# A change to a kernel

A Trainium2 kernel in Tile. Each change is traced through the code before it is run; then its result is given, and at the end why.

## The inputs

From the reference program:

~~~python
kernel_name = 'mk_prb_d1_jaxref_r4_58ec1c'
~~~

The reference program's inputs, by name, type and shape:

~~~text
L0_attn_inputs_q: float32 [16, 512, 256]
L0_attn_Wq: float32 [256, 256]
L0_attn_bq: float32 [256]
L0_attn_Wk: float32 [256, 256]
L0_attn_bk: float32 [256]
L0_attn_Wv: float32 [256, 256]
L0_attn_bv: float32 [256]
L0_attn_Wo: float32 [256, 256]
L0_attn_bo: float32 [256]
L0_ffn_w_in: float32 [1024, 256]
L0_ffn_w_out: float32 [256, 512]
L0_ffn_w1: float32 [1024, 256]
L0_ffn_w2: float32 [8, 256, 512]
L0_ffn_wg: float32 [2, 256]
L0_ffn_we: float32 [8, 256]
L0_ffn_gb: float32 [2]
L0_ffn_eb: float32 [8]
~~~

## The kernel

This version passes the check below.

~~~python
import itertools
from contextlib import ExitStack, nullcontext
import concourse.bass as bass
import concourse.tile as tile
from concourse import mybir
from concourse._compat import with_exitstack
from concourse.bass import ts
from concourse.masks import make_identity
FP = mybir.dt.float32
AF = mybir.ActivationFunctionType
ALU = mybir.AluOpType
AX = mybir.AxisListType
P = 128
LN_EPS = 1e-5
ATT_EPS = 1e-6
@with_exitstack
def block_kernel(
    ctx: ExitStack,
    tc: tile.TileContext,
    x: bass.AP,
    wq: bass.AP,
    wk: bass.AP,
    wv: bass.AP,
    wo: bass.AP,
    bq: bass.AP,
    bk: bass.AP,
    bv: bass.AP,
    bo: bass.AP,
    w_in: bass.AP,
    w1: bass.AP,
    w_out: bass.AP,
    w2: bass.AP,
    wg: bass.AP,
    we: bass.AP,
    gb: bass.AP,
    eb: bass.AP,
    out: bass.AP,
):
    nc = tc.nc
    B, S, D = x.shape
    G = wg.shape[1]
    E = we.shape[1]
    EG = E // G
    HID = w_out.shape[0]
    DH = 16
    KD = D // P
    KH = HID // P
    NT = S // P
    assert G == 2 and EG == 4 and D == 256 and S == 512
    PAIRS = [(g * EG + i, g * EG + i + d) for g in range(G) for d in range(1, EG) for i in range(EG - d)]
    NP = len(PAIRS)
    GP = NP // G
    TT = B * NT
    TILES = TT + NP - 1
    LINE = [0, 1, 2, 3, 0, 2, 1, 3]
    SPOT = [0, 1, 2, 4, 6, 3]
    NL = len(LINE)
    BASE = D + 2
    ROW = HID + BASE
    SURE, STEP = 67, 4
    AHEAD = 3
    TG = 8
    TR = 5
    assert TT % TG == 0
    const = ctx.enter_context(tc.tile_pool(name="const", bufs=1))
    wp = ctx.enter_context(tc.tile_pool(name="weights", bufs=1))
    keep = ctx.enter_context(tc.tile_pool(name="keep", bufs=1))
    work = ctx.enter_context(tc.tile_pool(name="work", bufs=2))
    one = ctx.enter_context(tc.tile_pool(name="one", bufs=1))
    small = ctx.enter_context(tc.tile_pool(name="small", bufs=2))
    dram = ctx.enter_context(tc.tile_pool(name="dram", bufs=1, space=bass.MemoryType.DRAM))
    ps_mm = ctx.enter_context(tc.tile_pool(name="ps_mm", bufs=6, space=bass.MemoryType.PSUM))
    ps_y = ctx.enter_context(tc.tile_pool(name="ps_y", bufs=2, space=bass.MemoryType.PSUM))
    h_d = dram.tile([TT * P, ROW], FP, name="h_d")
    xn_d = [dram.tile([S, D], FP, name=f"xn_d_{i}") for i in range(2)]
    q_d = [dram.tile([S, D], FP, name=f"q_d_{i}") for i in range(2)]
    out_rows = out.rearrange("b s d -> (b s) d")
    x_all, kk_all, qq_all, xn_all = (
        keep.tile([P, 2, NT, D], FP, name=f"{n}_all") for n in ("x", "kk", "qq", "xn")
    )
    hs_all = keep.tile([P, KH, S], FP, name="hs_all")
    def load_x(b, pieces=1):
        xt = x_all[:, b % 2]
        n = NT // pieces
        for i in range(pieces):
            nc.sync.dma_start(
                out=xt[:, ts(i, n), :], in_=x[b, ts(i, n * P), :].rearrange("(t p) d -> p t d", p=P)
            )
        return xt
    Q = 32
    NQ = P // Q
    def by_quadrant(a):
        return a.rearrange("p (q c i) -> p c q i", q=NQ, i=Q)
    eps_sb = const.tile([P, 1], FP)
    nc.gpsimd.memset(eps_sb, LN_EPS)
    ident = const.tile([P, P], FP)
    make_identity(nc, ident)
    root = const.tile([P, 1], FP)
    nc.scalar.activation(root, eps_sb, AF.Sqrt)
    xs = {0: load_x(0, NT)}
    KR = D + E + G
    wkr_sb = wp.tile([P, KD, KR], FP)
    nc.scalar.dma_start(out=wkr_sb[:, :, 0:D], in_=wk.rearrange("(p c) f -> p c f", p=P))
    nc.gpsimd.dma_start(out=wkr_sb[:, :, D : D + E], in_=we.rearrange("(p c) e -> p c e", p=P))
    nc.gpsimd.dma_start(out=wkr_sb[:, :, D + E : KR], in_=wg.rearrange("(p c) e -> p c e", p=P))
    wq_sb = wp.tile([P, KD, D], FP)
    nc.scalar.dma_start(out=wq_sb, in_=wq.rearrange("(p c) f -> p c f", p=P))
    bkr_sb = const.tile([P, KR], FP)
    nc.gpsimd.dma_start(out=bkr_sb[:, 0:D], in_=bk.partition_broadcast(P))
    nc.gpsimd.dma_start(out=bkr_sb[:, D : D + E], in_=eb.partition_broadcast(P))
    nc.gpsimd.dma_start(out=bkr_sb[:, D + E : KR], in_=gb.partition_broadcast(P))
    bq_sb = const.tile([P, D], FP)
    nc.gpsimd.dma_start(out=bq_sb, in_=bq.partition_broadcast(P))
    bv_sb = const.tile([P, KD], FP)
    for q in range(NQ):
        nc.gpsimd.dma_start(
            out=bv_sb[ts(q, Q)], in_=bv[ts(q, KD * Q)].rearrange("(c i) -> i c", i=Q)
        )
    bo_sb = const.tile([P, D], FP)
    nc.gpsimd.dma_start(out=bo_sb, in_=bo.partition_broadcast(P))
    if B > 1:
        xs[1] = load_x(1)
    w1_sb = wp.tile([P, KD, 2 * HID], FP)
    nc.sync.dma_start(out=w1_sb, in_=w1.rearrange("(p c) f -> p c f", p=P))
    win_sb = wp.tile([P, KD, 2 * HID], FP)
    nc.sync.dma_start(out=win_sb, in_=w_in.rearrange("(p c) f -> p c f", p=P))
    wv_sb = wp.tile([P, KD, D], FP)
    for k in range(KD):
        for c in range(KD):
            nc.sync.dma_start(
                out=wv_sb[:, k, ts(c, P)].rearrange("p (q i) -> p q i", i=Q), in_=by_quadrant(wv[ts(k, P), :])[:, c]
            )
    wo_sb = wp.tile([P, KD, D], FP)
    for q in range(NQ):
        nc.sync.dma_start(
            out=wo_sb[ts(q, Q)], in_=wo[ts(q, KD * Q), :].rearrange("(c i) d -> i c d", i=Q)
        )
    wout_sb = wp.tile([P, KH, D], FP)
    nc.sync.dma_start(out=wout_sb, in_=w_out.rearrange("(c p) d -> p c d", p=P))
    w2_sb = wp.tile([P, KH, G * NL * D], FP)
    def load_expert(i):
        W = HID // NQ
        for q in range(NQ):
            tc.keep_in_program_order(nc.sync.dma_start(
                out=w2_sb[ts(q, Q), :, ts(i, D)],
                in_=w2[ts(q, W), i // NL * EG + LINE[i % NL], :].rearrange("(c j) d -> j c d", j=Q),
            ))
    ones = const.tile([P, P], FP)
    nc.gpsimd.memset(ones, 1.0)
    headmask = const.tile([P, P], FP)
    nc.gpsimd.affine_select(
        out=headmask, in_=ones, pattern=[[-DH, P // DH], [0, DH]],
        compare_op=ALU.is_ge, fill=0.0, base=0, channel_multiplier=1,
    )
    nc.gpsimd.affine_select(
        out=headmask, in_=headmask, pattern=[[DH, P // DH], [0, DH]],
        compare_op=ALU.is_ge, fill=0.0, base=DH - 1, channel_multiplier=-1,
    )
    before = const.tile([P, P], FP)
    nc.gpsimd.affine_select(
        out=before, in_=ones, pattern=[[1, P]],
        compare_op=ALU.is_gt, fill=0.0, base=0, channel_multiplier=-1,
    )
    place = const.tile([P, NT * G, EG], FP)
    for j in range(EG):
        nc.gpsimd.memset(place[:, :, j : j + 1], float(j))
    BF = mybir.dt.bfloat16
    count = const.tile([P, P], BF)
    nc.gpsimd.iota(count, pattern=[[1, P]], base=0, channel_multiplier=0,
                   allow_small_or_imprecise_dtypes=True)
    number = const.tile([P, TT], BF)
    nc.gpsimd.iota(number, pattern=[[1, TT]], base=1, channel_multiplier=0,
                   allow_small_or_imprecise_dtypes=True)
    row = const.tile([P, 1], FP)
    nc.gpsimd.iota(row, pattern=[[0, 1]], base=0, channel_multiplier=1,
                   allow_small_or_imprecise_dtypes=True)
    first_slot = const.tile([P, TR], FP)
    nc.gpsimd.iota(first_slot, pattern=[[P, TR]], base=0, channel_multiplier=TR * P,
                   allow_small_or_imprecise_dtypes=True)
    steps = const.tile([P, NP], FP)
    spots = [(g * NL + i) * D for g in range(G) for i in SPOT]
    for c in range(NP):
        nc.gpsimd.memset(steps[:, c : c + 1], float(spots[c] - (spots[c - 1] if c else 0)))
    hot = keep.tile([P, TT, NP], BF)
    ahead_of = keep.tile([P, TT + 1, NP], BF)
    nc.gpsimd.memset(ahead_of[:, 0, :], 0.0)
    last_xn, last_copy = [], []
    def turn(to, rows, tag, b, parts):
        blocks = work.tile([P, S // Q, KD * Q], FP, tag="blocks", name=f"{tag}_{b}")
        for q in range(NQ):
            nc.sync.dma_start(
                out=blocks[ts(q, Q)],
                in_=rows[:, ts(q, KD * Q)].rearrange("(n j) m -> j n m", j=Q),
            )
        def place():
            return nc.vector.transpose(
                to.rearrange("p c (n j) -> p n c j", j=Q),
                blocks.rearrange(f"p n {parts} -> p n c i", i=Q),
            )
        return place
    def normalize(b):
        xt = xs[b]
        st = small.tile([P, NT, 6], FP, tag="st", name=f"st_{b}")
        mv = small.tile([P, NT, 2], FP, tag="mv", name=f"mv_{b}")
        sd = small.tile([P, NT], FP, tag="sd", name=f"sd_{b}")
        rs = small.tile([P, NT], FP, tag="rs", name=f"rs_{b}")
        xn = xn_all[:, b % 2]
        n = 1 if b == 0 else NT
        made = []
        for g in range(0, NT, n):
            with tc.issue_after(last_xn[-1].ins) if last_xn else nullcontext():
                for t in range(g, g + n):
                    nc.vector.bn_stats(out=st[:, t, :], in_=xt[:, t, :])
            for t in range(g, g + n):
                nc.vector.bn_aggr(out=mv[:, t, :], in_=st[:, t, :])
            with tc.issue_after(last_copy[-1].ins) if last_copy else nullcontext():
                nc.scalar.activation(sd[:, g : g + n], mv[:, g : g + n, 1], AF.Sqrt, bias=eps_sb)
            nc.vector.reciprocal(rs[:, g : g + n], sd[:, g : g + n])
            for t in range(g, g + n):
                made.append(nc.vector.tensor_scalar(
                    xn[:, t, :], xt[:, t, :], mv[:, t, 0:1], rs[:, t : t + 1],
                    ALU.subtract, ALU.mult,
                ))
        last_xn[:] = made[-1:]
        xnT = work.tile([P, KD, S], FP, tag="xnT", name=f"xnT_{b}")
        if b < 2:
            for t in range(NT):
                pt = ps_mm.tile([P, KD, P], FP, tag="mm", name=f"pt_{b}_{t}")
                for c in range(KD):
                    nc.tensor.transpose(
                        pt[:, c, :], xn[:, t, :].rearrange("p (m c) -> p c m", c=KD)[:, c], ident
                    )
                last_copy.append(nc.scalar.copy(xnT[:, :, ts(t, P)], pt))
            return xn, xnT, None
        last_copy.clear()
        nc.sync.dma_start(out=xn_d[b % 2].rearrange("(t p) d -> p t d", p=P), in_=xn)
        return xn, xnT, turn(xnT, xn_d[b % 2], "xb", b, "(i c)")
    def residual(b):
        res = work.tile([P, NT, BASE], FP, tag="res", name=f"res_{b}")
        nc.gpsimd.tensor_tensor(
            res[:, :, 0:D], xs.pop(b), bo_sb.unsqueeze(1).to_broadcast([P, NT, D]), ALU.add
        )
        return res
    def feature_map(b, y, tag):
        low = one.tile([P, NT, D], FP, tag="low", name=f"{tag}_{b}")
        nc.vector.tensor_scalar(low, y, 0.0, None, ALU.min)
        nc.scalar.activation(low, low, AF.Exp)
        nc.vector.scalar_tensor_tensor(y, y, 0.0, low, ALU.max, ALU.add)
    def project(b, xnT):
        kk = kk_all[:, b % 2]
        qq = qq_all[:, b % 2]
        lg = small.tile([P, NT, E + G], FP, tag="lg", name=f"lg_{b}")
        for t in range(NT):
            pk = ps_mm.tile([P, KR], FP, tag="mm", name=f"pk_{b}_{t}")
            for k in range(KD):
                nc.tensor.matmul(
                    pk, lhsT=xnT[:, k, ts(t, P)], rhs=wkr_sb[:, k, :],
                    start=(k == 0), stop=(k == KD - 1),
                )
            nc.vector.tensor_tensor(kk[:, t, :], pk[:, 0:D], bkr_sb[:, 0:D], ALU.add)
            nc.vector.tensor_tensor(lg[:, t, :], pk[:, D:KR], bkr_sb[:, D:KR], ALU.add)
        feature_map(b, kk, "km")
        for t2 in range(0, NT, 2):
            pq = ps_mm.tile([P, 2, D], FP, tag="mm", name=f"pq_{b}_{t2}")
            for t in (0, 1):
                for k in range(KD):
                    nc.tensor.matmul(
                        pq[:, t, :], lhsT=xnT[:, k, ts(t2 + t, P)], rhs=wq_sb[:, k, :],
                        start=(k == 0), stop=(k == KD - 1),
                    )
            nc.vector.tensor_tensor(
                qq[:, t2 : t2 + 2, :], pq, bq_sb.unsqueeze(1).to_broadcast([P, 2, D]), ALU.add
            )
        feature_map(b, qq, "qm")
        return qq, kk, lg
    def route(b, lg, res):
        def tl(n, tag):
            return small.tile([P, NT, n], FP, tag=tag, name=f"{tag}_{b}")
        def grouped(a):
            return a.rearrange("p t (g e) -> p t g e", g=G)
        def spread(a):
            return a.unsqueeze(3).to_broadcast([P, NT, G, EG])
        mx = tl(G + 1, "mx")
        nc.vector.tensor_reduce(mx[:, :, 0:G], grouped(lg[:, :, 0:E]), AX.X, ALU.max)
        nc.vector.tensor_reduce(mx[:, :, G : G + 1], lg[:, :, E : E + G], AX.X, ALU.max)
        ex = tl(E + G, "ex")
        nc.vector.tensor_tensor(
            grouped(ex[:, :, 0:E]), grouped(lg[:, :, 0:E]), spread(mx[:, :, 0:G]), ALU.subtract
        )
        nc.vector.tensor_tensor(
            ex[:, :, E : E + G], lg[:, :, E : E + G],
            mx[:, :, G : G + 1].to_broadcast([P, NT, G]), ALU.subtract,
        )
        nc.scalar.activation(ex, ex, AF.Exp)
        sm = tl(G + 1, "sm")
        nc.vector.tensor_reduce(sm[:, :, 0:G], grouped(ex[:, :, 0:E]), AX.X, ALU.add)
        nc.vector.tensor_reduce(sm[:, :, G : G + 1], ex[:, :, E : E + G], AX.X, ALU.add)
        nc.vector.reciprocal(sm, sm)
        gm = tl(G, "gm")
        e0, e1 = ex[:, :, E : E + 1], ex[:, :, E + 1 : E + 2]
        nc.vector.tensor_tensor(gm[:, :, 0:1], e0, e1, ALU.is_ge)
        nc.vector.tensor_tensor(gm[:, :, 1:2], e0, e1, ALU.is_lt)
        pe = tl(E, "pe")
        nc.vector.tensor_tensor(
            grouped(pe), grouped(ex[:, :, 0:E]), spread(sm[:, :, 0:G]), ALU.mult
        )
        pf = pe.rearrange("p t (g e) -> p (t g) e", g=G)
        wins = small.tile([P, NT * G, EG], FP, tag="wins", name=f"wins_{b}")
        beats = small.tile([P, NT * G, EG - 1], FP, tag="beats", name=f"beats_{b}")
        nc.gpsimd.tensor_copy(wins, place)
        for s in range(1, EG):
            n = EG - s
            nc.vector.tensor_tensor(beats[:, :, 0:n], pf[:, :, 0:n], pf[:, :, s:EG], ALU.is_ge)
            nc.vector.tensor_tensor(wins[:, :, 0:n], wins[:, :, 0:n], beats[:, :, 0:n], ALU.add)
            nc.vector.tensor_tensor(
                wins[:, :, s:EG], wins[:, :, s:EG], beats[:, :, 0:n], ALU.subtract
            )
        sel = small.tile([P, NT * G, EG], FP, tag="sel", name=f"sel_{b}")
        nc.vector.scalar_tensor_tensor(
            sel, wins, EG - 2.5, gm.rearrange("p t g -> p (t g)").unsqueeze(2).to_broadcast([P, NT * G, EG]),
            ALU.is_ge, ALU.mult,
        )
        nc.vector.tensor_tensor(
            pe, pe, sm[:, :, G : G + 1].to_broadcast([P, NT, E]), ALU.mult
        )
        mine = hot[:, ts(b, NT), :]
        marks = mine.rearrange("p t (g c) -> p (t g) c", g=G)
        parts = small.tile([P, 2, NT * G, GP], FP, tag="parts", name=f"parts_{b}")
        c = 0
        for d in range(1, EG):
            n = EG - d
            nc.vector.tensor_tensor(
                marks[:, :, c : c + n], sel[:, :, 0:n], sel[:, :, d:EG], ALU.mult
            )
            i, j = (0, 1) if d < EG - 1 else (1, 0)
            nc.vector.tensor_tensor(
                parts[:, i, :, c : c + n], marks[:, :, c : c + n], pf[:, :, 0:n], ALU.mult
            )
            nc.vector.tensor_tensor(
                parts[:, j, :, c : c + n], marks[:, :, c : c + n], pf[:, :, d:EG], ALU.mult
            )
            c += n
        for i in range(2):
            nc.vector.tensor_reduce(
                res[:, :, D + i : D + i + 1],
                parts[:, i].rearrange("p (t g) c -> p t (g c)", g=G), AX.X, ALU.add,
            )
        for t in range(b * NT, (b + 1) * NT):
            nc.gpsimd.tensor_tensor(ahead_of[:, t + 1, :], ahead_of[:, t, :], hot[:, t, :], ALU.add)
    def between(b, n):
        if b + 2 >= B:
            for _ in range(n or 0):
                next(steps_of_order)
    def hidden_rows(b, xnT, then):
        for t in range(NT):
            halves = []
            for half in range(2):
                ph = ps_mm.tile([P, HID], FP, tag="mm", name=f"phr_{b}_{t}_{half}")
                for k in range(KD):
                    nc.tensor.matmul(
                        ph, lhsT=xnT[:, k, ts(t, P)], rhs=w1_sb[:, k, ts(half, HID)],
                        start=(k == 0), stop=(k == KD - 1),
                    )
                halves.append(ph)
            sa = work.tile([P, HID], FP, tag="sa", name=f"sa_hr_{b}_{t}")
            nc.scalar.activation(sa, halves[0], AF.Silu)
            hr = work.tile([P, HID], FP, tag="hr", name=f"hr_{b}_{t}", bufs=3)
            nc.vector.tensor_tensor(hr, halves[1], sa, ALU.mult)
            nc.sync.dma_start(out=h_d[ts(b * NT + t, P), 0:HID], in_=hr)
            between(b, then(t))
    def hidden(b, xnT):
        h = hs_all
        made = []
        for f in range(KH):
            halves = []
            for half in range(2):
                ph = ps_mm.tile([P, S], FP, tag="mm", name=f"phs_{b}_{f}_{half}")
                for k in range(KD):
                    nc.tensor.matmul(
                        ph, lhsT=win_sb[:, k, ts(half * KH + f, P)], rhs=xnT[:, k, :],
                        start=(k == 0), stop=(k == KD - 1),
                    )
                halves.append(ph)
            sa = work.tile([P, S], FP, tag="sa", name=f"sa_hs_{b}_{f}")
            made.append((
                nc.scalar.activation(sa, halves[0], AF.Silu),
                nc.vector.tensor_tensor(h[:, f, :], halves[1], sa, ALU.mult),
            ))
        return h, made
    def key_sum(b, kk):
        k2 = one.tile([P, 2, D], FP, tag="k2", name=f"k2_{b}")
        nc.gpsimd.tensor_tensor(k2, kk[:, 0:2, :], kk[:, 2:4, :], ALU.add)
        nc.gpsimd.tensor_tensor(k2[:, 0, :], k2[:, 0, :], k2[:, 1, :], ALU.add)
        pks = ps_mm.tile([P, D], FP, tag="mm", name=f"pks_{b}")
        nc.tensor.matmul(pks, lhsT=ones, rhs=k2[:, 0, :], start=True, stop=True)
        ksb = work.tile([P, D], FP, tag="ksb", name=f"ksb_{b}")
        nc.vector.tensor_copy(ksb, pks)
        return ksb
    def summarize(b, xn, kk):
        pxk = ps_mm.tile([P, KD, D], FP, tag="mm", name=f"pxk_{b}")
        for c in range(KD):
            for t in range(NT):
                nc.tensor.matmul(
                    pxk[:, c, :], lhsT=xn[:, t, ts(c, P)], rhs=kk[:, t, :],
                    start=(t == 0), stop=(t == NT - 1),
                )
        xk = one.tile([P, KD, D], FP, tag="xk", name=f"xk_{b}")
        nc.scalar.copy(xk, pxk)
        return xk
    def mix(b, xk, ksb):
        pvk = ps_mm.tile([P, KD, P], FP, tag="mm", name=f"pvk_{b}")
        for c in range(KD):
            for k in range(KD):
                nc.tensor.matmul(
                    pvk[:, c, :], lhsT=wv_sb[:, k, ts(c, P)],
                    rhs=by_quadrant(xk[:, k, :])[:, c],
                    start=(k == 0), stop=(k == KD - 1),
                )
        vk = one.tile([P, KD, P], FP, tag="vk", name=f"vk_{b}")
        for c in range(KD):
            nc.vector.scalar_tensor_tensor(
                vk[:, c, :].rearrange("p (q i) -> p q i", i=Q), by_quadrant(ksb)[:, c],
                bv_sb[:, c : c + 1], pvk[:, c, :].rearrange("p (q i) -> p q i", i=Q),
                ALU.mult, ALU.add,
            )
        nc.vector.tensor_tensor(
            vk, vk, headmask.unsqueeze(1).to_broadcast([P, KD, P]), ALU.mult
        )
        pm = ps_mm.tile([P, KD, D], FP, tag="mm", name=f"pm_{b}")
        for c in range(KD):
            nc.tensor.matmul(
                pm[:, c, :], lhsT=vk[:, c, :], rhs=wo_sb[:, c, :], start=True, stop=True
            )
        kvo = one.tile([P, KD, D], FP, tag="kvo", name=f"kvo_{b}")
        nc.scalar.copy(kvo, pm)
        return kvo
    def attend(b, qq, ksb):
        H = D // DH
        qk = one.tile([P, NT, D], FP, tag="low", name=f"qk_{b}")
        nc.vector.tensor_tensor(qk, qq, ksb.unsqueeze(1).to_broadcast([P, NT, D]), ALU.mult)
        rz = small.tile([P, NT * H], FP, tag="rz", name=f"rz_{b}")
        nc.vector.tensor_reduce(
            rz, qk.rearrange("p t (h e) -> p (t h) e", e=DH), AX.X, ALU.add
        )
        nc.vector.tensor_scalar(rz, rz, ATT_EPS, None, ALU.max)
        nc.vector.reciprocal(rz, rz)
        nc.vector.tensor_tensor(
            qq.rearrange("p t (h e) -> p (t h) e", e=DH),
            qq.rearrange("p t (h e) -> p (t h) e", e=DH),
            rz.unsqueeze(2).to_broadcast([P, NT * H, DH]), ALU.mult,
        )
        nc.sync.dma_start(out=q_d[b % 2].rearrange("(t p) d -> p t d", p=P), in_=qq)
        qT = one.tile([P, KD, S], FP, tag="qT", name=f"qT_{b}")
        return qT, turn(qT, q_d[b % 2], "qb", b, "(c i)")
    def outputs(b, t, qT, kvo, hs):
        if b + 2 < B:
            po = ps_y.tile([P, D], FP, tag="py", name=f"po_{b}_{t}")
        else:
            po = ps_mm.tile([P, D], FP, tag="mm", name=f"po_{b}_{t}")
        parts = [(hs[:, f, ts(t, P)], wout_sb[:, f, :]) for f in range(KH)]
        parts += [(qT[:, c, ts(t, P)], kvo[:, c, :]) for c in range(KD)]
        for i, (a, w) in enumerate(parts):
            nc.tensor.matmul(po, lhsT=a, rhs=w, start=(i == 0), stop=(i == len(parts) - 1))
        return po
    def gather(b, res, qT, kvo, hs, placed, then):
        for t in range(NT):
            po = outputs(b, t, qT, kvo, hs)
            with tc.issue_after(placed.ins) if placed and t > 1 else nullcontext():
                nc.vector.tensor_tensor(res[:, t, 0:D], po, res[:, t, 0:D], ALU.add)
            nc.sync.dma_start(out=h_d[ts(b * NT + t, P), HID:ROW], in_=res[:, t, :])
            between(b, then(t))
    def order():
        I32, U32 = mybir.dt.int32, mybir.dt.uint32
        total = keep.tile([P, NP], FP)
        nc.vector.tensor_copy(total, ahead_of[:, TT, :])
        pc = ps_mm.tile([P, 2 * NP], FP, tag="mm", name="pc")
        tc.keep_in_program_order(
            nc.tensor.matmul(pc[:, 0:NP], lhsT=before, rhs=total, start=True, stop=True)
        )
        nc.tensor.matmul(pc[:, NP:], lhsT=ones, rhs=total, start=True, stop=True)
        pcs = keep.tile([P, 2 * NP], FP)
        nc.vector.tensor_copy(pcs, pc)
        ci = keep.tile([P, NP], I32)
        nc.vector.tensor_scalar(ci, pcs[:, NP:], float(P - 1), None, ALU.add)
        nc.vector.tensor_scalar(ci, ci, 7, 7, ALU.arith_shift_right, ALU.logical_shift_left)
        PAD = 8
        runs = [keep.tile([P, PAD + NP], FP, name=f"runs_{i}") for i in range(2)]
        for r in runs:
            nc.gpsimd.memset(r, 0.0)
        nc.vector.tensor_copy(runs[0][:, PAD:], ci)
        for i, d in enumerate((1, 2, 4, 8)):
            a, r = runs[i % 2], runs[(i + 1) % 2]
            nc.vector.tensor_tensor(r[:, PAD:], a[:, PAD:], a[:, PAD - d : PAD - d + NP], ALU.add)
        starts = runs[0][:, PAD - 1 : PAD - 1 + NP]
        off = keep.tile([P, NP], FP)
        nc.vector.tensor_tensor(off, pcs[:, 0:NP], starts, ALU.add)
        sl = one.tile([P, TT, NP], FP, tag="low", name="sl")
        nc.vector.tensor_tensor(
            sl, ahead_of[:, 0:TT, :], off.unsqueeze(1).to_broadcast([P, TT, NP]), ALU.add
        )
        nc.vector.tensor_tensor(sl, sl, hot, ALU.mult)
        slot = keep.tile([P, TT], I32)
        slf = keep.tile([P, TT], FP)
        nc.vector.tensor_reduce(slf, sl, AX.X, ALU.add)
        nc.vector.tensor_copy(slot, slf)
        part = keep.tile([P, 2, TT], I32)
        nc.vector.tensor_scalar(part[:, 0, :], slot, P - 1, None, ALU.bitwise_and)
        nc.vector.tensor_scalar(part[:, 1, :], slot, 7, None, ALU.arith_shift_right)
        place_of = keep.tile([P, 2, TT], BF)
        nc.vector.tensor_copy(place_of, part)
        at = keep.tile([P, TR, NP], FP)
        nc.vector.tensor_tensor(
            at, starts.unsqueeze(1).to_broadcast([P, TR, NP]),
            first_slot.unsqueeze(2).to_broadcast([P, TR, NP]), ALU.is_le,
        )
        nc.vector.tensor_tensor(
            at, steps.unsqueeze(1).to_broadcast([P, TR, NP]), at, ALU.mult
        )
        of = keep.tile([P, TR], FP)
        nc.vector.tensor_reduce(of, at, AX.X, ALU.add)
        where = keep.tile([P, TR], I32)
        nc.vector.tensor_copy(where, of)
        yield
        pi = ps_y.tile([P, 2 * TILES], FP, tag="py", name="pi")
        los = x_all.rearrange("p b t d -> p (b t d)").bitcast(BF).rearrange("p (n t j) -> p n t j", t=TG, j=P)
        his = [
            a[:, B % 2].rearrange("p t d -> p (t d)").bitcast(BF)[:, 0 : TG * 2 * TILES].rearrange(
                "p (t i n) -> p t i n", t=TG, i=2
            )
            for a in (qq_all, kk_all, xn_all)
        ]
        def marks(g):
            row_of, tile_of = (place_of[:, i, ts(g, TG)].unsqueeze(2) for i in range(2))
            lo, hi = los[:, g % 4], his[g % 3]
            nc.vector.tensor_tensor(
                lo, count.unsqueeze(1).to_broadcast([P, TG, P]), row_of.to_broadcast([P, TG, P]),
                ALU.is_equal,
            )
            at_tile = one.tile([P, TG, TILES], BF, tag="at_tile", name=f"at_tile_{g}")
            nc.vector.tensor_tensor(
                at_tile, count[:, 0:TILES].unsqueeze(1).to_broadcast([P, TG, TILES]),
                tile_of.to_broadcast([P, TG, TILES]), ALU.is_equal,
            )
            nc.vector.tensor_tensor(
                hi[:, :, 0, :], at_tile,
                number[:, ts(g, TG)].unsqueeze(2).to_broadcast([P, TG, TILES]), ALU.mult,
            )
            nc.vector.tensor_scalar(hi[:, :, 1, :], at_tile, row, None, ALU.mult)
        def add(g):
            for t in range(TG):
                tc.keep_in_program_order(nc.tensor.matmul(
                    pi, lhsT=los[:, g % 4, t, :], rhs=his[g % 3][:, t].rearrange("p i n -> p (i n)"),
                    start=(g + t == 0), stop=(g * TG + t == TT - 1),
                ))
        for g in range(TT // TG + 2):
            if g > 1:
                add(g - 2)
                yield
            if g < TT // TG:
                marks(g)
                yield
        pis = keep.tile([P, 2, TILES], FP)
        nc.vector.tensor_copy(pis.rearrange("p i n -> p (i n)"), pi)
        free = keep.tile([P, TILES], FP)
        nc.vector.tensor_scalar(free, pis[:, 0, :], 0.0, float(2 * TT * P), ALU.is_equal, ALU.mult)
        tok = keep.tile([P, TILES], FP)
        nc.vector.scalar_tensor_tensor(
            tok, pis[:, 0, :], float(P), pis[:, 1, :], ALU.mult, ALU.add
        )
        filled = keep.tile([1, 1], I32)
        nc.vector.tensor_scalar(
            filled, runs[0][0:1, PAD + NP - 1 : PAD + NP], 1.0 / P, None, ALU.mult
        )
        source = keep.tile([P, TILES], U32)
        nc.vector.tensor_scalar(source, tok, float(-P), 0.0, ALU.add, ALU.max)
        goal = keep.tile([P, TILES], U32)
        nc.vector.scalar_tensor_tensor(goal, tok, float(-P), free, ALU.add, ALU.add)
        yield source, goal, where, filled
    regs = []
    rows_of = [a.rearrange("p a b c -> p (a b c)") for a in (qq_all, x_all, kk_all, xn_all)]
    class Tiles:
        def __init__(self, tiles, source, goal, where):
            self.tiles, self.source, self.goal, self.where = tiles, source, goal, where
            self.n = len(tiles)
        def rows(self):
            hg = rows_of[self.tiles[0] // 2 % len(rows_of)][:, 0 : 2 * ROW]
            self.hg = hg.rearrange("p (n r) -> p n r", n=2)
            for j, i in enumerate(self.tiles):
                nc.gpsimd.indirect_dma_start(
                    out=self.hg[:, j], out_offset=None, in_=h_d,
                    in_offset=bass.IndirectOffsetOnAxis(ap=self.source[:, i : i + 1], axis=0),
                )
            return self
        def turn(self, after=(None, None)):
            n, W = self.n, HID // NQ
            behind = [(lambda i=i: tc.issue_after(i.ins)) if i else nullcontext for i in after]
            self.hT = work.tile([P, KH, 2 * P], FP, tag="xnT", name=f"hT_{self.tiles[0]}")
            to = self.hT.rearrange("p c (n a j) -> p n c a j", n=2, a=NQ)[:, 0:n]
            near = 1
            there = work.tile([P, NQ - near, 2, W], FP, tag="blocks", name=f"hb_{self.tiles[0]}")
            for a in range(near, NQ):
                for q in range(NQ):
                    with behind[0]():
                        nc.scalar.copy(
                            there[ts(q, Q), a - near, 0:n, :], self.hg[ts(a, Q), 0:n, ts(q, W)]
                        )
            for a in range(near):
                for q in range(NQ):
                    with behind[1]():
                        nc.vector.transpose(
                            to[ts(q, Q), :, :, a, :],
                            self.hg[ts(a, Q), 0:n, ts(q, W)].rearrange("p n (c i) -> p n c i", i=Q),
                        )
            for a in range(near, NQ):
                with behind[1]():
                    nc.vector.transpose(
                        to[:, :, :, a, :],
                        there[:, a - near, 0:n, :].rearrange("p n (c i) -> p n c i", i=Q),
                    )
            return self
        def sums(self):
            for j, i in enumerate(self.tiles):
                if i % TR == 0:
                    _, regs[:] = nc.values_load_multi_w_load_instructions(
                        self.where[i // TR : i // TR + 1, :], engines=[mybir.EngineType.PE],
                        min_val=0, max_val=(G * NL - 2) * D,
                        skip_runtime_bounds_check_because="a sum of steps up to one of the pairs, whatever the counts",
                    )
                py = ps_mm.tile([P, 2, D], FP, tag="mm", name=f"py_{i}")
                for f in range(KH):
                    nc.tensor.matmul(
                        py.rearrange("p j d -> p (j d)"), lhsT=self.hT[:, f, ts(j, P)],
                        rhs=w2_sb[:, f, bass.ds(regs[i % TR], 2 * D)],
                        start=(f == 0), stop=(f == KH - 1),
                    )
                base = self.hg[:, j, HID:ROW]
                y = work.tile([P, D], FP, tag="y", name=f"y_{i}", bufs=4)
                nc.vector.scalar_tensor_tensor(
                    y, py[:, 0, :], base[:, D : D + 1], base[:, 0:D], ALU.mult, ALU.add
                )
                nc.vector.scalar_tensor_tensor(
                    y, py[:, 1, :], base[:, D + 1 : D + 2], y, ALU.mult, ALU.add
                )
                stored = nc.gpsimd.indirect_dma_start(
                    out=out_rows,
                    out_offset=bass.IndirectOffsetOnAxis(ap=self.goal[:, i : i + 1], axis=0),
                    in_=y, in_offset=None, bounds_check=TT * P - 1, oob_is_err=False,
                )
                tc.declare_no_dep(stored.ins, group="out", reason="no two tiles write to the same row")
                tc.add_to_no_dep_group("out", stored.ins)
    def front(b, xnT):
        res = residual(b)
        qq, kk, lg = project(b, xnT)
        route(b, lg, res)
        return res, qq, kk
    waiting = list(range(G * NL))
    normed = {0: normalize(0)}
    fronts = {0: front(0, normed[0][1])}
    normed[1] = normalize(1)
    queries = {}
    xs[2] = load_x(2)
    for b in range(B):
        xn, xnT, _ = normed.pop(b)
        res, qq, kk = fronts.pop(b)
        if b + 1 < B:
            fronts[b + 1] = front(b + 1, normed[b + 1][1])
        if b + 2 == B:
            nc.sync.dma_start(
                out=h_d[ts(b + 1, S), HID:ROW].rearrange("(t p) h -> p t h", p=P), in_=fronts[b + 1][0]
            )
            steps_of_order = order()
        if b + 1 == B:
            hidden_rows(b, xnT, dict.fromkeys(range(NT), 2).get)
            *lists, filled = next(steps_of_order)
            tiles = [Tiles(list(range(i, min(i + 2, SURE))), *lists) for i in range(0, SURE, 2)]
        xk = summarize(b, xn, kk)
        if b == 0:
            sums = key_sum(0, kk)
            queries[0] = attend(0, qq, sums)
        if b + 2 < B:
            normed[b + 2] = normalize(b + 2)
        if b + 3 < B:
            xs[b + 3] = load_x(b + 3)
        if b + 1 < B:
            hidden_rows(b, xnT, {2: 1}.get)
        ksb, (qT, turned) = sums, queries.pop(b)
        turned()
        if b + 1 < B:
            sums = key_sum(b + 1, fronts[b + 1][2])
            queries[b + 1] = attend(b + 1, fronts[b + 1][1], sums)
        if b + 2 == B:
            next(steps_of_order)
        if b + 1 == B:
            for w in tiles[:AHEAD]:
                w.rows()
        hs, made = hidden(b, xnT)
        kvo = mix(b, xk, ksb)
        if b + 2 == B:
            next(steps_of_order)
        if b + 1 < B:
            gather(b, res, qT, kvo, hs, normed[b + 2][2]() if b + 2 < B else None, {0: 2, 1: 2, 3: 2}.get)
        for e in waiting[: 2 if b + 1 < B else G * NL]:
            load_expert(e)
        waiting = waiting[2:]
    n = nc.values_load(
        filled, min_val=TT, max_val=TILES,
        skip_runtime_bounds_check_because="whole tiles for all tokens, a part of a tile more for a pair",
    )
    for i, w in enumerate(tiles[: AHEAD - 1]):
        w.turn(made[2 * i + 1])
    for g, w in enumerate(tiles):
        if g + AHEAD < len(tiles):
            tiles[g + AHEAD].rows()
        if g + AHEAD - 1 < len(tiles):
            tiles[g + AHEAD - 1].turn()
        w.sums()
    def rest(i):
        if i < TILES:
            with tc.If(n > i):
                more = [
                    Tiles(list(range(j, min(j + 2, TILES))), *lists)
                    for j in range(i, min(i + STEP, TILES), 2)
                ]
                for w in more:
                    w.rows().turn()
                for w in more:
                    w.sums()
                rest(i + STEP)
    rest(SURE)
    for half, queue in enumerate((nc.sync, nc.scalar)):
        far = work.tile([P, 2, D], FP, tag="hr", name=f"far_{half}", bufs=3)
        queue.dma_start(
            out=far, in_=out[B - 1, ts(half, 2 * P), :].rearrange("(t p) d -> p t d", p=P)
        )
        for j in range(2):
            t = 2 * half + j
            po = outputs(B - 1, t, qT, kvo, hs)
            y = work.tile([P, D], FP, tag="y", name=f"last_{t}", bufs=4)
            nc.vector.tensor_tensor(y, po, far[:, j], ALU.add)
            (nc.sync, nc.scalar)[t % 2].dma_start(out=out[B - 1, ts(t, P), :], in_=y)
def kernel(**inputs):
    import numpy as np
    import concourse.bacc as bacc
    from concourse.bass_utils import run_bass_kernel_spmd
    attn = {k[len("L0_attn_"):]: np.asarray(v) for k, v in inputs.items() if k.startswith("L0_attn_")}
    ffn = {k[len("L0_ffn_"):]: np.asarray(v) for k, v in inputs.items() if k.startswith("L0_ffn_")}
    x = attn["inputs_q"]
    given = {
        "x": x,
        "wq": attn["Wq"], "wk": attn["Wk"], "wv": attn["Wv"], "wo": attn["Wo"],
        "bq": attn["bq"], "bk": attn["bk"], "bv": attn["bv"], "bo": attn["bo"],
        "w_in": ffn["w_in"].T, "w1": ffn["w1"].T, "w_out": ffn["w_out"].T,
        "w2": ffn["w2"].transpose(2, 0, 1),
        "wg": ffn["wg"].T, "we": ffn["we"].T, "gb": ffn["gb"], "eb": ffn["eb"],
    }
    nc = bacc.Bacc("TRN2", target_bir_lowering=False, num_devices=1)
    arrays, aps = {}, {}
    for name, a in given.items():
        a = np.ascontiguousarray(a)
        arrays[f"in_{name}"] = a
        aps[name] = nc.dram_tensor(
            f"in_{name}", a.shape, mybir.dt.from_np(a.dtype), kind="ExternalInput"
        ).ap()
    aps["out"] = nc.dram_tensor("out_0", x.shape, mybir.dt.from_np(x.dtype), kind="ExternalOutput").ap()
    with tile.TileContext(nc) as tc:
        block_kernel(tc, **aps)
    r = run_bass_kernel_spmd(nc, [arrays], core_ids=[0])
    return r.results[0]["out_0"]
~~~

## The check

Each version is built for the chip and then run in the instruction-level simulator with its race detector on. The run must end, and the outputs must be finite and agree with the reference within bounds. A version can fail by a data race, a semaphore race, a deadlock, NaN or inf, wrong values, a read of memory that it has not written, or a refusal by the build. The simulator fills memory that was never written with NaN and refuses most reads of bytes that still belong to an earlier tile. Tile gives a tile its slot at its first write; tiles of one tag take their slots in the order in which the code first writes them, while other ready work may be reordered; a deadlock over slots is found when the kernel is built.

## Change 1, to the kernel above

~~~diff
--- before.py
+++ after.py
@@ -453,14 +453,16 @@
         qT = one.tile([P, KD, S], FP, tag="qT", name=f"qT_{b}")
         return qT, turn(qT, q_d[b % 2], "qb", b, "(c i)")
     def outputs(b, t, qT, kvo, hs):
-        if b + 2 < B:
+        if b + 2 < B or (b + 1 == B and t == 0):
             po = ps_y.tile([P, D], FP, tag="py", name=f"po_{b}_{t}")
         else:
             po = ps_mm.tile([P, D], FP, tag="mm", name=f"po_{b}_{t}")
         parts = [(hs[:, f, ts(t, P)], wout_sb[:, f, :]) for f in range(KH)]
         parts += [(qT[:, c, ts(t, P)], kvo[:, c, :]) for c in range(KD)]
         for i, (a, w) in enumerate(parts):
-            nc.tensor.matmul(po, lhsT=a, rhs=w, start=(i == 0), stop=(i == len(parts) - 1))
+            step = nc.tensor.matmul(po, lhsT=a, rhs=w, start=(i == 0), stop=(i == len(parts) - 1))
+            if b + 1 == B:
+                tc.keep_in_program_order(step)
         return po
     def gather(b, res, qT, kvo, hs, placed, then):
         for t in range(NT):
@@ -726,6 +728,7 @@
                 for w in more:
                     w.sums()
                 rest(i + STEP)
+    first_po = outputs(B - 1, 0, qT, kvo, hs)
     rest(SURE)
     for half, queue in enumerate((nc.sync, nc.scalar)):
         far = work.tile([P, 2, D], FP, tag="hr", name=f"far_{half}", bufs=3)
@@ -734,7 +737,7 @@
         )
         for j in range(2):
             t = 2 * half + j
-            po = outputs(B - 1, t, qT, kvo, hs)
+            po = outputs(B - 1, t, qT, kvo, hs) if t else first_po
             y = work.tile([P, D], FP, tag="y", name=f"last_{t}", bufs=4)
             nc.vector.tensor_tensor(y, po, far[:, j], ALU.add)
             (nc.sync, nc.scalar)[t % 2].dma_start(out=out[B - 1, ts(t, P), :], in_=y)
~~~

### Trace

1. The hunks in order.
   - `outputs`: for `b + 1 == B and t == 0` the tile `po` moves from pool `ps_mm` tag "mm" (6 slots) to `ps_y` tag "py" (2 slots). Every matmul of batch B-1's outputs is passed to `tc.keep_in_program_order(step)`.
   - After `def rest`: `first_po = outputs(B - 1, 0, qT, kvo, hs)` is issued before `rest(SURE)`, so before the `tc.If` chain.
   - Tail loop: t = 0 uses `first_po`; t = 1..3 call `outputs` as before.

2. Sizes. D = 256, so `po` is [128, 256] fp32, 1 KiB per partition, padded to one bank. `ps_mm` takes 6 banks and `ps_y` 2, which is all 8. The tag "py" already holds `po_b_t` of [P, D] and `pi` of [P, 2*TILES]. TT = B*4 and TILES = TT + 11; SURE = 67 suggests TT near 64, B = 16, TILES = 75, so `pi` is 150 fp32, 600 bytes. The new tile adds no slot and no bank.

3. Does "py" have a free slot at `first_po`? The users in order of first write are `po_b_t` for b = 0..B-3 (4 each, 56 at B = 16), then `pi`, first written by `add(0)`, then `po_15_0`. With two slots, `po_15_0` needs the release of the last `po_13_3` or `pi`. `po_13_3` is read by the vector add in `gather`, long before. `pi` is last read by `nc.vector.tensor_copy(pis..., pi)`, produced by the final `next(steps_of_order)` in iteration B-1. Neither depends on anything after the If, so the slot comes free.

4. Are the operands of `first_po` ready? It reads `hs` (`hs_all`, written by `hidden(15, ...)`), `wout_sb`, `qT` ("qT", bufs=1, written by `turned()` at b = 15) and `kvo` (`one`, bufs=1). All are written inside the loop for b = B-1. No later writer of `hs_all`, "qT" or "kvo" exists: `Tiles` uses tags "xnT", "blocks", "y", "mm". The values equal those the old call read.

5. Accumulation bits. The group of `po_15_0` is KH + KD matmuls, start on the first, stop on the last. The Trainium skill's PSUM page says the first matmul's flag clears the whole bank's written bits in the quadrants it covers. Could another group share that bank? Tiles are padded to one bank, so the If bodies' `py` tiles sit in `ps_mm` banks, and the held bank keeps its data through the If. No "py" tile is first written afterwards.

6. Does holding `first_po` across the If block other work? Inside `rest`, `w.sums()` allocates `ps_mm` "mm" tiles only; `py = ps_mm.tile(...)` is a variable name, the tag is "mm". `w.rows().turn()` writes SBUF. So nothing within the If waits on the slot of `first_po`. Its release follows the vector add at t = 0, after the If. No cycle.

7. Does `keep_in_program_order` create a cycle? Earlier marked instructions are w2 loads on the sync queue, the `before` matmul in `order()` and the `add(g)` matmuls on PE. The new marks come after all of these in the code. If the marks chain across the kernel, the new matmuls wait for prior marked PE work, `add(7)`'s matmuls in iteration B-1, and w2 DMAs. All w2 loads precede. If marking orders against every earlier PE instruction, `first_po` follows the 67 sure tiles' matmuls, which depend on gathers and y slots, none of which needs `first_po`.

8. Tail tiles t = 1..3 are still "mm", six slots, each first written after the If in program order. Tiles inside the If must be released there: their readers are the vector ops in `sums`. `po_15_1` is written after `po_15_0`'s matmuls, and the vector adds run in order t = 0, 1, 2, 3. The first add needs `far_0`, a DMA from `out`, plus `first_po`. Tag "hr" has 3 slots, unchanged.

9. Is the read of `out` by `far` still ordered after scatters? The scatter stores carry `declare_no_dep` for group "out" among themselves; `far` is not put in that group by the printed lines, and its place in the code is unchanged. `first_po` touches neither `out` nor `h_d`.

10. Does `keep_in_program_order` accept a matmul? `tc.keep_in_program_order(nc.tensor.matmul(...))` already stands in `add`, with the same argument kind. `step` shadows nothing: `STEP` and `steps` are other names. `first_po` is bound before the tail loop, and `qT, kvo, hs` hold batch B-1's values there.

11. PSUM collision: vector reads `first_po` after the last matmul by a tracked dependence. The other banks in use by PE at that time are "mm" banks, apart from the "py" ones.

12. Weighing: the riskiest new access is the `ps_y` tile held over the conditional blocks. It is closed by `pi`'s last read in `pis` and by `sums` allocating only from `ps_mm`. The residue is how the scheduler treats the marks around an If, which the printed lines do not show failing. The forecast is a pass.

Verdict before the run: it passes the check (chance of passing: 85 in 100).

### Result

The version passed the check.

## Why change 1 passed

A near version deadlocked:

~~~text
DeadlockException: Deadlock detected!
Tile py_67_6740 (needed by I-6685, BassTileConditionalBlock from kernel.py::721) is waiting for a slot of tag 'mm' of pool 'ps_mm' (bufs=6); only 1 of that tag's slots is held (by po_15_0_6678), but this control-flow block can't start until as many are free as its body uses.
If the tiles on a line above must be live at the same time, raise bufs= for their tag or give some of them another tag.
  line 768, in kernel: with tile.TileContext(nc) as tc:
~~~

From that version to this one:

~~~diff
--- before.py
+++ after.py
@@ -454,5 +454,5 @@
         return qT, turn(qT, q_d[b % 2], "qb", b, "(c i)")
     def outputs(b, t, qT, kvo, hs):
-        if b + 2 < B:
+        if b + 2 < B or (b + 1 == B and t == 0):
             po = ps_y.tile([P, D], FP, tag="py", name=f"po_{b}_{t}")
         else:
~~~

The early `first_po = outputs(B - 1, 0, qT, kvo, hs)` writes a PSUM tile that stays live across the whole `tc.If` chain, because its only reader, the vector add at t = 0, also needs `far_0`, a DMA from `out` that waits for the stores to `out` in `rest(SURE)`. The rule, as the message puts it for this block: it can't start until as many slots of tag "mm" are free as its body uses, here all six.

Each If body calls `w.sums()`, which takes `ps_mm` "mm" tiles. With TILES = 75, the first body covers tiles 67 to 70 and nests 71 to 74, so eight "mm" tiles are first written in it against six slots. The near version left `po_15_0` in "mm". One held slot of six sufficed to stop the block, as the message says: only `po_15_0_6678` holds one, and `py_67_6740` waits. The holder's reader depends, through `far_0`, on the block's stores to `out`, so the slot never frees.

The condition `or (b + 1 == B and t == 0)` puts `po_15_0` in `ps_y` tag "py" instead. No line inside `rest` takes a "py" tile, so all six "mm" slots can be free at the block. The slot in "py" is itself obtainable, since `po_13_3` and `pi` have their last reads before the call: in `gather` and in `nc.vector.tensor_copy(pis.rearrange("p i n -> p (i n)"), pi)`. The printed message comes from the build, so no program results.

On a chip. No chip run of this version is shown, and a pass in the simulator leaves that open.

The trace in hindsight. The forecast was right. Step 6 decided it, with steps 2 and 3: the held tile sits in a tag that no If body takes, and the two-slot tag has a free slot when it is written. Step 6 is loose in "`w.sums()` allocates `ps_mm` "mm" tiles only": it also takes `y` from `work`, tag "y"; that tag is not held by `first_po`. The trace did not state the block's start rule, that as many slots of tag "mm" as its body uses, here all six, must be free at once, which is why "mm" would have failed. Step 4 is false in "All are written inside the loop for b = B-1": `wout_sb` is loaded once, before the loop; it is still written before the call, so the conclusion holds. Step 2's estimate of B = 16 is confirmed by the name `po_15_0`. Step 7 rested on a guess about how the order marks chain; the build passing settles that no cycle arises from them here.

To carry over. When a PSUM tile is written before a `tc.If` and read after it, check that its pool tag is not one the block's body draws on, nested blocks included, or that bufs= leaves as many of that tag's slots free as the body uses, since the block needs those slots free before it starts.
